# A change to a kernel

A Trainium2 kernel in raw Bass. Each change is traced through the code before it is run; then its result is given, and at the end why.

## The inputs

From the reference program:

~~~python
kernel_name = 'mk_gps_d1_gnn_r8_a6d8d4'
~~~

The reference program's inputs, by name, type and shape:

~~~text
x: float32 [6250, 256]
src: int32 [200000]
dst: int32 [200000]
L0_gnn_W: float32 [256, 256]
L0_gnn_b: float32 [256]
L0_gnn_prelu_a: float32 [256]
L0_mix_W_qkv: float32 [256, 384]
L0_mix_W_out: float32 [128, 256]
L0_mix_b_out: float32 [256]
L0_ffn_Wg: float32 [256, 8]
L0_ffn_bg: float32 [8]
L0_ffn_bias: float32 [8]
L0_ffn_W1: float32 [8, 256, 512]
L0_ffn_b1: float32 [8, 512]
L0_ffn_W2: float32 [8, 512, 256]
L0_ffn_b2: float32 [8, 256]
~~~

## The kernel

This version passes the check below. Parts that the changes do not touch are left out, as marked.

~~~python
from contextlib import ExitStack
import concourse.bass as bass
from concourse import mybir
F32 = mybir.dt.float32
BF16 = mybir.dt.bfloat16
I32 = mybir.dt.int32
U32 = mybir.dt.uint32
ALU = mybir.AluOpType
ACT = mybir.ActivationFunctionType
AX_X = mybir.AxisListType.X
P = 128
NODES, D = 6250, 256
EDGES = 200000
KC = D // P
HEADS, HEAD = 4, 32
HID = HEADS * HEAD
EXPERTS, EXPERT_DIM = 8, 512
FC = EXPERT_DIM // P
EPS = 1e-5
BLOCKS = -(-NODES // P)
LAST_ROWS = NODES - (BLOCKS - 1) * P
# ... lines 22 to 32 left out
PARTS = 3
# ... lines 34 to 37 left out
PER_GROUP = 2
ALL_GROUPS = TILES // GROUP
SLICE = 7
# ... lines 41 to 44 left out
SECTIONS = ALL_GROUPS // SLICE // SECTION
# ... lines 46 to 48 left out
BEFORE_COUNT = 18
AFTER_COUNT = 3
SPLIT = BEFORE_COUNT + 2 * SECTIONS + AFTER_COUNT
PER_SEVENTH = (BLOCKS - SPLIT) // 7
QUAD = 4
QUADS = (BLOCKS - 1) // QUAD
OFF_GRID = 1.0e6
def gps_layer(nc, x, src, dst, w_gnn, b_gnn, prelu_a, w_qkv, w_out, b_out, w_gate, b_gate, gate_bias,
              w1, b1, w2, b2, out, table, xnt):
    assert EDGES <= TILES * P and GROUPS == 4 and BLOCKS % 2 == 1
    with ExitStack() as ctx:
        def sb(name, shape, dt=F32):
            return ctx.enter_context(nc.sbuf_tensor(name, shape, dt))
        def sem(name):
            return ctx.enter_context(nc.semaphore(name))
        def wait(eng, semaphore, value):
            if isinstance(value, int) and value <= 0:
                return
            eng.wait_ge(semaphore, value)
        s_passed = {name: sem(f"s_passed_{name}") for name in ("act", "dve", "pool", "pe")}
        def passed(eng, name):
            eng.sem_inc(s_passed[name], 1)
# ... lines 71 to 119 left out
        x_all = acc_region[:, 0:BLOCKS * D].rearrange("p (b d) -> p b d", d=D)
# ... lines 121 to 127 left out
        assert 4 * D + SEVENTH * PARTS * D // 2 <= kv_at
        gathered = g_region[:, :].rearrange("p (t d) -> p t d", d=PARTS * D)
        base_bc = w_region[:, 2 * D:2 * D + COLS // GROUP]
        def words(at, n, dt=F32):
            return g_region[:, 2 * at:2 * (at + n)].bitcast(dt)
# ... lines 133 to 145 left out
        assert slot + COLS <= g_words - COLS
# ... lines 147 to 155 left out
        assert SECTIONS * STACK * REACH <= 2 * COLS and SECTIONS * REACH <= 512
# ... lines 157 to 159 left out
        group_at = GROUP * PARTS * D // 2
        hot_g = words(group_at, 2 * GROUP * P // 2).bitcast(BF16).rearrange("p (r t n) -> p r t n", r=2, t=GROUP)
        iota_n = words(group_at + GROUP * P, P)
        shifted = words(group_at + GROUP * P + P, 4 * GROUP)
        xt_buf = x_ld[:, :, :].rearrange("p r (k n) -> p r k n", k=KC)
        wgnn_sb = x2_t[:, :, :, :].rearrange("p r k n -> p r (k n)")
        hid_flat = hid_t[:, :, :, :].rearrange("p r f n -> p (r f n)")
        stat6 = hid_flat[:, 0:6 * BLOCKS].rearrange("p (b s) -> p b s", s=6)
        ln = hid_flat[:, 6 * BLOCKS:14 * BLOCKS].rearrange("p (r b) -> p r b", r=8)
        b1_rows = agg_t[0:EXPERTS * FC, 0, :]
        rows = xt_ld[:, :, :, :].rearrange("p r k n -> p (r k n)")[0:1, :]
        rows2 = h_ld[:, :, :, :].rearrange("p r k n -> p (r k n)").bitcast(F32)[0:1, 0:D + 2 * EXPERTS]
        exp_t = [acc[:, :, :].rearrange("p r d -> p (r d)"), hid_flat[:, 0:QUAD * P]]
        exp_n = [x2_t[:, :, :, :].rearrange("p r k n -> p (r k n)"), hid_flat[:, QUAD * P:2 * QUAD * P]]
        kmax7 = gate[:, 0, :]
        ctx_m, ctx_mt = tmp[:, 0:P], tmp[:, P:2 * P]
        ctx_w = xn2[:, :]
        wq_t = hid_t[:, 1, 0:KC, :]
        s_pad = sem("s_pad")
        s_edges = [sem("s_edges_src"), sem("s_edges_dst")]
        s_x = [sem(f"s_x{n}") for n in range(6)]
        s_w = sem("s_w")
        s_wb = sem("s_wb")
        s_split = sem("s_split")
        s_ident = sem("s_ident")
        s_const = sem("s_const")
        s_rawf = sem("s_rawf")
        s_turned = sem("s_turned")
        s_src = sem("s_src")
        s_dst = sem("s_dst")
        s_cast = sem("s_cast")
        s_base = sem("s_base")
        s_basebc = sem("s_basebc")
        s_var = sem("s_var")
        s_std = sem("s_std")
        s_ln = sem("s_ln")
        s_bn = sem("s_bn")
        s_bc = sem("s_bc")
        s_slice = sem("s_slice")
        s_counted = sem("s_counted")
        s_bccopied = sem("s_bccopied")
        s_deg = sem("s_deg")
        s_zeros = sem("s_zeros")
        s_xn = sem("s_xn")
        s_tr = sem("s_tr")
        s_xt = sem("s_xt")
        s_hv = sem("s_hv")
        s_kept = sem("s_kept")
        s_spill = [sem(f"s_spill{r}") for r in range(2)]
        ps_tr = [psum[0], psum[1]]
        ps_hv = [psum[2], psum[3]]
        ps_count = psum_all[0:STACK * LO, 4 * 512:4 * 512 + SECTIONS * HALF_BANK]
        assert STACK * REACH <= HALF_BANK and SECTIONS * HALF_BANK <= 4 * 512
        assert (BLOCKS - SPLIT) % 7 == 0
        X_LOADS = [(0, 4), (4, 12), (12, 24), (24, 36), (36, 48), (48, 49)]
        def over_blocks(eng, body, lo, hi):
            if lo == 0:
                body(0, 0)
                body(1, 1)
                lo = 2
            fours = (hi - lo) // 4
            if fours > 1:
                with eng.Fori(0, fours) as four:
                    for n in range(4):
                        body(four * 4 + (lo + n), (lo + n) % 2)
                lo += 4 * fours
            for b in range(lo, hi):
                body(b, b % 2)
        def row(ap):
            return ap.rearrange("p a d -> p (a d)")
        def at_least(b, n):
            return not isinstance(b, int) or b >= n
        def project_act(act):
            def scale(b, r):
                wait(act, s_tr, b - 1)
                passed(act, "act")
                act.activation(xn_buf[:, r, :], row(x_all[:, bass.ds(b, 1), :]), ACT.Identity,
                               scale=ln[:, 5, bass.ds(b, 1)], bias=ln[:, 6, bass.ds(b, 1)]).then_inc(s_xn, 1)
            def turned(b, r):
                act.wait_ge(s_tr, b + 1)
                wait(act, s_hv, b - 1)
# ... lines 241 to 250 stand in the diff
                act.copy(row(x_all[:, bass.ds(b, 1), :]), ps_hv[r][:, 0:D])
                act.copy(kv_all[:, bass.ds(b, 1), :, :].rearrange("p a r n -> p (a r n)"),
                         ps_hv[r][:, D:2 * D]).then_inc(s_kept, 1)
            def body(b, r):
# ... lines 255 to 264 stand in the diff
                wait(pe, s_kept, b - 1)
                for k in range(KC):
                    pe.matmul(ps_hv[r][:, 0:D], xt_buf[:, r, k, :], wgnn_sb[:, k, :],
                              start=(k == 0), stop=(k == KC - 1))
                for k in range(KC):
                    pe.matmul(ps_hv[r][:, D:D + P], xt_buf[:, r, k, :], wqkv_sb[:, k, 2 * HID:3 * HID],
                              start=(k == 0), stop=(k == KC - 1))
                for k in range(KC):
                    last = pe.matmul(ps_hv[r][:, D + P:D + 2 * P], wqkv_sb[:, k, HID:2 * HID],
                                     xt_buf[:, r, k, :], start=(k == 0), stop=(k == KC - 1))
                last.then_inc(s_hv, 1)
            def body(b, r):
                pe.wait_ge(s_xn, b + 1)
                wait(pe, s_xt, b - 1)
                for k in range(KC):
                    last = pe.transpose(ps_tr[r][:, k * P:(k + 1) * P], xn_buf[:, r, k * P:(k + 1) * P], ident[:])
                last.then_inc(s_tr, 1)
# ... lines 282 to 287 stand in the diff
                whole = (CHUNKS - 1) * P * P
                rest = FULL_TILES - (CHUNKS - 1) * P
                sp.wait_ge(s_pad, 3)
                for n, edges in ((1, dst), (0, src)):
                    raw = raw_i[:, n * COLS:(n + 1) * COLS].rearrange("t (c e) -> t c e", e=P)
                    sp.dma_start(raw[:, 0:CHUNKS - 1, :],
                                 edges[0:whole].rearrange("(c t e) -> t c e", t=P, e=P)).then_inc(s_edges[n], 16)
                    sp.dma_start(raw[0:rest, CHUNKS - 1, :],
# ... lines 296 to 304 stand in the diff
                sp.dma_start(x_all[0:LAST_ROWS, BLOCKS - 1, :], x[(BLOCKS - 1) * P:NODES, :]).then_inc(s_x[5], 16)
                sp.dma_start(wout_sb[:], w_out).then_inc(s_wb, 16)
                sp.dma_start(wgate_sb[:], w_gate.rearrange("(k p) d -> p k d", p=P)).then_inc(s_wb, 16)
                sp.dma_start(b1_rows, b1.rearrange("e (f n) -> (e f) n", n=P)).then_inc(s_wb, 16)
                sp.dma_start(b2_f, b2).then_inc(s_wb, 16)
                for to, bias in ((rows[:, 0:D], b_gnn), (rows[:, D:2 * D], prelu_a), (rows2[:, 0:D], b_out),
                                 (rows2[:, D:D + EXPERTS], b_gate),
                                 (rows2[:, D + EXPERTS:D + 2 * EXPERTS], gate_bias)):
                    sp.dma_start(to, bias.rearrange("(a n) -> a n", a=1)).then_inc(s_wb, 16)
                sp.wait_ge(s_split, 5)
                for i in range(PARTS):
                    for j in range(PARTS):
                        at = (i * PARTS + j) * EXPERTS
                        sp.dma_start(b2_parts[at:at + EXPERTS, :], b2_split[:, j, :]).then_inc(s_wb, 16)
                sp.wait_ge(s_wb, (9 + PAIRS_OF_PARTS) * 16)
            @block.gpsimd
            def _(pool):
                last = (CHUNKS - 1) * P
                pool.memset(raw_i[:, last:COLS], 0).then_inc(s_pad, 1)
                pool.memset(raw_i[:, COLS + last:2 * COLS], -1).then_inc(s_pad, 1)
                pool.memset(x_all[:, BLOCKS - 1, :], 0.0).then_inc(s_pad, 1)
                pool.memset(eps_sb[:], EPS).then_inc(s_const, 1)
                pool.memset(ones[:], 1.0).then_inc(s_const, 1)
                pool.memset(ident[:], 0.0).then_inc(s_ident, 1)
                pool.wait_ge(s_ident, 1)
                pool.affine_select(out=ident[:], in_=ident[:], compare_op=ALU.not_equal, fill=1.0, base=0,
                                   pattern=[[-1, P]], channel_multiplier=1).then_inc(s_ident, 1)
                pool.iota(iota_w[:], [[1, WINDOW]], base=0, channel_multiplier=0,
                          allow_small_or_imprecise_dtypes=True).then_inc(s_const, 1)
                pool.memset(small[0:1, 256:258], 0.0).then_inc(s_const, 1)
                pool.iota(ramp, [[PER_GROUP, COLS // GROUP], [0, GROUP]], base=-PER_GROUP, channel_multiplier=0,
# ... lines 336 to 341 stand in the diff
                for n in (1, 0):
                    pe.wait_ge(s_rawf, 2 - n)
                    for c in range(CHUNKS):
                        last = pe.transpose(psum[4 * n + c // 4][:, c % 4 * P:(c % 4 + 1) * P],
                                            raw_f[:, n * COLS + c * P:n * COLS + (c + 1) * P], ident[:])
                    last.then_inc(s_turned, 1)
                pe.wait_ge(s_src, 1)
                pe.wait_ge(s_dst, 1)
                pe.wait_ge(s_w, 2 * 16)
                body, products = project_pe(pe)
                over_blocks(pe, body, 0, 6)
                pe.wait_ge(s_base, 1)
                pe.wait_ge(s_const, 6)
                pe.matmul(psum[7][:, 0:COLS // GROUP], ones[0:1, :], small[0:1, 0:COLS // GROUP],
                          start=True, stop=True).then_inc(s_basebc, 1)
                over_blocks(pe, body, 6, 8)
                pe.wait_ge(s_wb, 9 * 16)
                pe.matmul(psum[5][:, 0:2 * D], ones[0:1, :], rows, start=True, stop=True)
# ... lines 360 to 366 left out
                over_blocks(pe, body, 8, BEFORE_COUNT)
# ... lines 368 to 374 left out
                def slice_(section, i, r):
                    pe.wait_ge(s_slice, section * SECTION + (i + 1))
                    area = ps_count[:, bass.ds(section * HALF_BANK, STACK * REACH)].rearrange(
                        "p (t c) -> p t c", t=STACK)
                    for g in range(SLICE):
                        at = (i * SLICE + g) * PER_GROUP
                        for t in range(g * GROUP, (g + 1) * GROUP, STACK):
                            last = pe.matmul(area[:, :, at:at + HI],
# ... lines 383 to 387 left out
                with pe.Fori(0, SECTIONS) as section:
                    for i in range(SECTION):
                        slice_(section, i, i % 2)
                        if i % 2 == 1:
                            body(section * 2 + (BEFORE_COUNT + i // 2), i // 2)
                zeros(False).then_inc(s_counted, 1)
                over_blocks(pe, body, SPLIT - AFTER_COUNT, SPLIT)
                pe.wait_ge(s_deg, 1)
                for h in range(P // LO):
                    pe.matmul(psum[5][:, 0:BLOCKS], select[:, h, :],
                              deg_lo[:, PER_GROUP:PER_GROUP + DEG_COLS].rearrange(
                                  "p (b h) -> p b h", h=P // LO)[:, :, h],
                              start=(h == 0), stop=(h == P // LO - 1))
                pe.matmul(psum[6][:, 0:1], ones[0:STACK * LO, :], flag[0:STACK * LO, 0:1], start=True, stop=True)
                pe.matmul(psum[6][:, 1:2], ones[0:1, :], flag[0:1, 2:3], start=True, stop=True)
                pe.matmul(psum[6][:, 2:3], ones[:], flag[:, 3:4], start=True, stop=True).then_inc(s_deg, 1)
            @block.scalar
            def _(act):
                act.wait_ge(s_turned, 2)
                for b in range(4):
                    m = min(512, COLS - 512 * b)
# ... lines 409 to 415 stand in the diff
                    act.activation(ln[:, 4, lo:hi], ln[:, 3, lo:hi], ACT.Sqrt, bias=eps_sb[:, 0:1]).then_inc(s_std, 1)
                roots(0)
                act.wait_ge(s_ln, 1)
                over_blocks(act, body, 0, 2)
                roots(1)
                over_blocks(act, body, 2, 4)
                act.wait_ge(s_ln, 2)
                over_blocks(act, body, 4, 8)
                for n in range(2, 6):
                    roots(n)
                act.wait_ge(s_basebc, 1)
                act.copy(base_bc, psum[7][:, 0:COLS // GROUP]).then_inc(s_bccopied, 1)
                act.wait_ge(s_bc, 1)
                act.copy(bgnn_bc[:], psum[5][:, 0:D])
                act.copy(prelu_bc[:], psum[5][:, D:2 * D])
                act.copy(bout_bc[:], psum[6][:, 0:D])
                act.copy(b1_t[:], psum[6][:, D:D + EXPERTS * FC])
                act.copy(gate_bc[:], psum[6][:, 3 * P:3 * P + EXPERTS]).then_inc(s_bccopied, 1)
                act.wait_ge(s_ln, 6)
                over_blocks(act, body, 8, SPLIT)
            @block.vector
            def _(dve):
                chain = [0]
                def link(ins):
                    chain[0] += 1
                    ins.then_inc(s_bn, 1)
# ... lines 442 to 454 stand in the diff
                    chain[0] += hi - lo
                    dve.wait_ge(s_bn, chain[0])
                    st = lambda m: stat6[:, lo:hi, m]
                    to = lambda m: ln[:, m, lo:hi]
                    link(dve.tensor_tensor(to(0), st(1), st(4), ALU.add))
                    link(dve.tensor_scalar(to(0), to(0), 0.5, None, ALU.mult))
                    link(dve.tensor_tensor(to(1), st(1), st(4), ALU.subtract))
                    link(dve.tensor_scalar(to(1), to(1), 0.5, None, ALU.mult))
                    link(dve.tensor_tensor(to(1), to(1), to(1), ALU.mult))
                    link(dve.tensor_tensor(to(2), st(2), st(5), ALU.add))
                    dve.scalar_tensor_tensor(out=to(3), in0=to(2), scalar=1.0 / D, in1=to(1),
                                             op0=ALU.mult, op1=ALU.add).then_inc(s_var, 1)
                def norms(n):
                    lo, hi = X_LOADS[n]
                    dve.wait_ge(s_std, n + 1)
                    link(dve.reciprocal(ln[:, 5, lo:hi], ln[:, 4, lo:hi]))
                    dve.scalar_tensor_tensor(out=ln[:, 6, lo:hi], in0=ln[:, 0, lo:hi], scalar=-1.0,
                                             in1=ln[:, 5, lo:hi], op0=ALU.mult, op1=ALU.mult).then_inc(s_ln, 1)
                dve.memset(hid_zero, 0.0).then_inc(s_zeros, 1)
                dve.wait_ge(s_const, 6)
                for n in (1, 0):
                    dve.wait_ge(s_edges[n], 3 * 16)
                    dve.tensor_copy(raw_f[:, n * COLS:(n + 1) * COLS],
                                    raw_i[:, n * COLS:(n + 1) * COLS]).then_inc(s_rawf, 1)
                variances(0)
                dve.wait_ge(s_turned, 1)
                for b in range(4):
                    m = min(512, COLS - 512 * b)
                    last = dve.tensor_copy(dst_t[:, 512 * b:512 * b + m], psum[4 + b][:, 0:m])
                last.then_inc(s_dst, 1)
                norms(0)
                variances(1)
                dve.wait_ge(s_dst, 1)
                first = small.bitcast(I32)[0:1, 0:COLS // GROUP]
                link(dve.tensor_copy(first, dst_t[0:1, :].rearrange("p (g t) -> p g t", t=GROUP)[:, :, 0]))
                link(dve.tensor_scalar(base[:], first, -LO, None, ALU.bitwise_and))
                dve.tensor_copy(small[0:1, 0:COLS // GROUP], base[:]).then_inc(s_base, 1)
# ... lines 492 to 504 stand in the diff
                    for digit, hot, width in ((digit_lo, hot_lo, LO), (digit_hi, hot_hi, HI)):
                        tiles = digit[:, bass.ds(n * (SLICE * GROUP), SLICE * GROUP)]
                        last = dve.tensor_tensor(
                            hot[:, r, :, :],
                            iota_w[:, 0:width].unsqueeze(1).to_broadcast([P, SLICE * GROUP, width]),
                            tiles.unsqueeze(2).to_broadcast([P, SLICE * GROUP, width]), ALU.is_equal)
                    last.then_inc(s_slice, 1)
                for r in range(2):
                    slice_(r, r, True)
                dve.wait_ge(s_bccopied, 1)
                groups = "p (g t) -> p g t"
                link(dve.tensor_tensor(rel[:].rearrange(groups, t=GROUP), dst_t.rearrange(groups, t=GROUP),
                                       base_bc.unsqueeze(2).to_broadcast(
                                           [P, COLS // GROUP, GROUP]), ALU.subtract))
                span = small[:, 480:488]
                dve.tensor_reduce(span[:, 0:1], rel[:, 0:FULL_TILES], AX_X, ALU.min)
                link(dve.tensor_reduce(span[:, 1:2], rel[:, 0:FULL_TILES], AX_X, ALU.max))
# ... lines 522 to 537 left out
                def part(ins):
# ... lines 539 to 541 left out
                part(dve.tensor_copy(b2_split[:, 0, :], b2_f))
                part(dve.tensor_tensor(b2_rest, b2_f, b2_split[:, 0, :], ALU.subtract))
                part(dve.tensor_copy(b2_split[:, 1, :], b2_rest))
                part(dve.tensor_tensor(b2_rest, b2_rest, b2_split[:, 1, :], ALU.subtract))
                part(dve.tensor_copy(b2_split[:, 2, :], b2_rest))
# ... lines 547 to 549 left out
                with dve.Fori(1, ALL_GROUPS // SLICE // 2) as pair:
# ... lines 551 to 582 left out
        with nc.Block() as block:
# ... lines 584 to 588 left out
            def _(dve):
                dve.wait_ge(r_iota, 1)
                with dve.If(dve.value_load(flag_i[0:1, 0:1], min_val=0, max_val=1) > 0):
                    dve.tensor_scalar(rel[:], rel[:], OFF_GRID, None, ALU.subtract)
                    with dve.Fori(0, ALL_GROUPS) as g:
                        as_i = lambda n: shifted[:, n * GROUP:(n + 1) * GROUP].bitcast(I32)
                        dve.tensor_copy(as_i(0), dst_t[:, bass.ds(g * GROUP, GROUP)]).then_inc(r_digit, 1)
# ... lines 596 to 608 left out
            def _(pe):
                with pe.If(pe.value_load(flag_i[0:1, 0:1], min_val=0, max_val=1) > 0):
                    pe.matmul(hist[:, 0:BLOCKS], hid_zero[:, 0:P], hid_zero[:, 0:BLOCKS], start=True, stop=False,
                              skip_group_check=True)
                    with pe.Fori(0, ALL_GROUPS) as g:
# ... lines 614 to 627 left out
        def over_sevenths(eng, body):
            for n in range(SEVENTH):
                body(0, n, n, n % 2)
            with eng.Fori(0, (7 - 1) // 2) as pair:
                for half in range(2):
                    for n in range(SEVENTH):
                        c = pair * 2 + (1 + half)
                        body(c, n, c * SEVENTH + n, (1 + half + n) % 2)
        with nc.Block() as block:
            @block.vector
            def _(dve):
# ... lines 639 to 643 left out
                def body(c, n, b, r):
                    if n == 0 and at_least(c, 1):
                        dve.tensor_reduce(kmax7[:, bass.ds(c - 1, 1)],
                                          kv_all[:, bass.ds((c - 1) * SEVENTH, SEVENTH), 1, :],
                                          mybir.AxisListType.XY, ALU.max)
                    dve.wait_ge(s_hi, b + 1)
                    wait(dve, s_low, b - (SEVENTH - 1))
                    dve.scalar_tensor_tensor(out=rest_buf[:, n, :], in0=row(x_all[:, bass.ds(b, 1), :]),
                                             scalar=dinv[:, bass.ds(b, 1)], in1=parts[:, n, 0, :],
                                             op0=ALU.mult, op1=ALU.subtract).then_inc(s_rest, 1)
                    if n > 0:
                        second_part(n - 1, b - 1)
                    if n == SEVENTH - 1:
                        second_part(n, b)
                over_sevenths(dve, body)
                last = BLOCKS - 1
                dve.tensor_reduce(kmax7[:, 6:7], kv_all[:, last - SEVENTH + 1:last, 1, :],
                                  mybir.AxisListType.XY, ALU.max)
                dve.tensor_reduce(kmax7[:, 7:8], kv_all[:, last, 1, 0:LAST_ROWS], AX_X, ALU.max
                                  ).then_inc(s_dinv, 1)
                dve.wait_ge(s_dinv, 2)
                dve.tensor_reduce(kmax[:, 1:2], kmax7, AX_X, ALU.max).then_inc(s_dinv, 1)
                dve.wait_ge(s_dinv, 3)
                dve.tensor_scalar(kmax[:, 0:1], kmax[:, 1:2], -1.0, None, ALU.mult)
            @block.gpsimd
            def _(pool):
                def body(c, n, b, r):
                    pool.wait_ge(s_mid, b + 1)
                    pool.tensor_tensor(parts[:, n, 2, :], rest_buf[:, n, :], parts[:, n, 1, :],
                                       ALU.subtract).then_inc(s_low, 1)
                over_sevenths(pool, body)
            @block.sync
            def _(sp):
                def store(c, n, b, r):
# ... lines 678 to 688 stand in the diff
                    if at_least(c, 1):
                        act.wait_ge(s_table[n], c * 16)
                    passed(act, "act")
                    act.activation(parts[:, n, 0, :], row(x_all[:, bass.ds(c * SEVENTH + n, 1), :]), ACT.Copy,
                                   scale=dinv[:, bass.ds(c * SEVENTH + n, 1)]).then_inc(s_hi, 1)
                def seventh(c, parity):
                    last = isinstance(c, int) and c == 6
                    for n in range(PER_SEVENTH):
                        b, r = c * PER_SEVENTH + (SPLIT + n), (SPLIT + parity * PER_SEVENTH + n) % 2
                        body(b, r)
                        first_part(c, 3 * n)
                        first_part(c, 3 * n + 1)
                        if not last or n == 0:
# ... lines 702 to 708 stand in the diff
                    first_part(c, 6)
                seventh(0, 0)
                with act.Fori(0, 2) as pair:
                    for half in range(2):
                        seventh(pair * 2 + (1 + half), (1 + half) % 2)
                seventh(5, 1)
                seventh(6, 0)
            @block.tensor
            def _(pe):
                body, products = project_pe(pe)
                over_blocks(pe, body, SPLIT, BLOCKS)
                products(BLOCKS - 1, 0)
        s_zero = sem("s_zero")
        def table_is_stored(eng):
            for n in range(SEVENTH):
                eng.wait_ge(s_table[n], 16 * 7)
        g_idx = sem("g_idx")
# ... lines 726 to 731 left out
        with nc.Block() as block:
            @block.vector
            def _(dve):
                with dve.If(dve.value_load(flag_i[0:1, 0:1], min_val=0, max_val=1) > 0):
# ... lines 736 to 738 left out
                    with dve.Fori(0, ALL_GROUPS) as g:
                        dve.tensor_copy(index[:, 0:GROUP], src_t[:, bass.ds(g * GROUP, GROUP)]).then_inc(g_idx, 1)
                        dve.tensor_copy(moved, dst_t[:, bass.ds(g * GROUP, GROUP)]).then_inc(g_shift, 1)
                        with dve.Fori(0, BLOCKS) as b:
# ... lines 743 to 749 left out
                            dve.tensor_tensor(acc_t[:, :, bass.ds(b * P, P)], acc_t[:, :, bass.ds(b * P, P)],
# ... lines 751 to 753 left out
            def _(pool):
                with pool.If(pool.value_load(flag_i[0:1, 0:1], min_val=0, max_val=1) > 0):
                    table_is_stored(pool)
                    with pool.Fori(0, ALL_GROUPS) as g:
                        pool.wait_ge(g_idx, g + 1)
                        passed(pool, "pool")
                        for t in range(GROUP):
                            pool.indirect_dma_start(
                                out=gathered[:, t, :], out_offset=None, in_=table[:, :],
                                in_offset=bass.IndirectOffsetOnAxis(ap=index[:, t:t + 1], axis=0)
                            ).then_inc(g_in, 16)
            @block.tensor
            def _(pe):
                with pe.If(pe.value_load(flag_i[0:1, 0:1], min_val=0, max_val=1) > 0):
                    with pe.Fori(0, ALL_GROUPS) as g:
                        pe.wait_ge(g_in, (g + 1) * (16 * GROUP))
                        passed(pe, "pe")
                        with pe.Fori(0, BLOCKS) as b:
                            pe.wait_ge(g_hot, g * BLOCKS + b + 1)
                            for c in range(KC):
                                for n in range(PARTS * GROUP):
                                    t, part = n // PARTS, n % PARTS
                                    at = part * D + c * P
                                    last = pe.matmul(ps_gen[:, c, :], gathered[:, t, at:at + P],
# ... lines 778 to 829 left out
        def over_steps(eng, body):
# ... lines 831 to 834 left out
            with eng.Fori(0, PAIRS - 1) as pair:
# ... lines 836 to 840 left out
        with nc.Block() as block:
            @block.sync
            def _(sp):
                def load_w1(e):
                    sp.dma_start(w1_sb[:, e, :, :], w1[e].rearrange("(k p) f -> p k f", p=P)).then_inc(s_w1[e], 16)
                def load_w2(e):
                    sp.dma_start(w2_sb[:, e, :, :], w2[e].rearrange("(f p) d -> p f d", p=P)).then_inc(s_w2[e], 16)
                def load(b, r, n):
                    wait(sp, s_res, (b - 1) * RES_OPS)
                    at = b * P
                    sp.dma_start(x_ld[0:n, r, :], x[bass.ds(at, n), :]).then_inc(s_ld[r], 16)
                    sp.dma_start(xt_ld[:, r, :, :].rearrange("p k n -> p (k n)"),
                                 xnt[bass.ds(b, 1), :, :].rearrange("a p n -> (a p) n")).then_inc(s_ld[r], 16)
                    sp.dma_start(h_ld[:, r, :, :].rearrange("p k d -> p (k d)"), table[bass.ds(at, P), :]).then_inc(s_ld[r], 16)
                def store(b, r, n):
                    sp.wait_ge(s_out, EXPERTS * (b + 1))
                    sp.dma_start(out[bass.ds(b * P, n), :], acc[0:n, r, :]).then_inc(s_store[r], 16)
                def body(s, r, agg, experts, stage):
                    if agg:
                        load(s, r, LAST_ROWS if isinstance(s, int) and s == BLOCKS - 1 else P)
                    if isinstance(s, int) and s == 0:
                        for e in range(2 * EXPERTS):
                            over = (e + 1) * FC * D - kv_at
                            if over > 0:
                                sp.wait_ge(s_exp_used, min(-(-over // (QUAD * 2 * P)), QUADS + 1))
                            if e < EXPERTS:
                                load_w1(e)
                            else:
                                load_w2(e - EXPERTS)
                    if experts:
                        last = isinstance(s, int) and s == BLOCKS + 1
                        store(s - 2, r, LAST_ROWS if last else P)
                sp.wait_ge(s_spill[0], 16 * (BLOCKS // 2 + 1))
                sp.wait_ge(s_spill[1], 16 * (BLOCKS // 2))
                table_is_stored(sp)
                over_steps(sp, body)
                sp.wait_ge(s_store[0], 16 * (BLOCKS // 2 + 1))
                sp.wait_ge(s_store[1], 16 * (BLOCKS // 2))
            @block.gpsimd
            def _(pool):
                table_is_stored(pool)
                with pool.Fori(0, BLOCKS) as s:
                    for q in range(GROUPS):
                        pool.wait_ge(s_idx, s * GROUPS + (q + 1))
                        passed(pool, "pool")
                        for t in range(q * GROUP, (q + 1) * GROUP):
                            pool.indirect_dma_start(
                                out=gathered[:, t, :], out_offset=None, in_=table[:, :],
                                in_offset=bass.IndirectOffsetOnAxis(ap=index[:, t:t + 1], axis=0)
                            ).then_inc(s_gath[q], 16)
            @block.scalar
            def _(act):
                def body(s, r, agg, experts, stage):
                    b, rb = s - 1, 1 - r
                    def relu(e):
                        if not experts:
                            return
                        at = (s - 2) * EXPERTS + e
                        act.wait_ge(s_h1, at + 1)
                        wait(act, s_h2, at - 1)
# ... lines 901 to 904 left out
                    if isinstance(s, int) and s == 0:
                        def exps(n, r):
                            act.activation(exp_t[r].rearrange("p (b n) -> p b n", n=P),
                                           kv_all[:, bass.ds(n * QUAD, QUAD), 1, :], ACT.Exp,
# ... lines 909 to 911 left out
                        with act.Fori(1, QUADS // 2) as pair:
# ... lines 913 to 917 left out
                        act.activation(exp_t[0][:, 0:LAST_ROWS], kv_all[:, BLOCKS - 1, 1, 0:LAST_ROWS], ACT.Exp,
# ... lines 919 to 929 left out
                    if stage:
# ... lines 931 to 933 left out
                        act.copy(agg_t[:], acc_t[:, :, bass.ds(b * P, P)]).then_inc(s_aggt, 1)
# ... lines 935 to 951 left out
            def _(dve):
                def one_hot(s, q):
                    tiles = rel[:, bass.ds(s * STEP_TILES + q * GROUP, GROUP)]
# ... lines 955 to 958 left out
                def fetch(s, q):
                    dve.tensor_copy(index[:, q * GROUP:(q + 1) * GROUP],
                                    src_t[:, bass.ds(s * STEP_TILES + q * GROUP, GROUP)]).then_inc(s_idx, 1)
                def add(s, q):
                    g = s * GROUPS + q
                    at = dve.value_load(base[0:1, bass.ds(g, 1)], min_val=0, max_val=NODES - 1)
# ... lines 965 to 968 left out
                    window = acc_t[:, :, bass.ds(at, WINDOW)]
# ... lines 970 to 974 left out
                def body(s, r, agg, experts, stage):
# ... lines 976 to 978 left out
                    def combine(e):
                        if not experts:
                            return
                        at = (s - 2) * EXPERTS + e
                        dve.wait_ge(s_h2, at + 1)
                        wait(dve, s_out, at)
# ... lines 985 to 1004 left out
                    if stage:
# ... lines 1006 to 1018 left out
                        dve.scalar_tensor_tensor(out=t1, in0=t0, scalar=dinv[:, bass.ds(b, 1)], in1=bgnn_bc[:],
# ... lines 1020 to 1096 left out
                def attention_sums(third):
# ... lines 1098 to 1101 left out
                    lo = third * (QUADS // 6)
                    if third == 0:
                        quad(0, 0)
                        quad(1, 1)
                        lo = 1
                    with dve.Fori(lo, (third + 1) * (QUADS // 6)) as pair:
                        for r in range(2):
                            quad(pair * 2 + r, r)
                    if third == 2:
                        quad(QUADS, 0, LAST_ROWS, P)
                def attention_matrix():
# ... lines 1113 to 1116 left out
                    for h in range(HEADS):
                        at = slice(h * HEAD, (h + 1) * HEAD)
                        last = dve.tensor_scalar(ctx_m[at, at], ps_y[0][at, at], flag[at, 3:4], HEAD ** -0.5,
# ... lines 1120 to 1136 left out
            def _(pe):
                def attention_sums(third):
# ... lines 1139 to 1145 left out
                    def products(n, r, rows_of=(P,) * QUAD):
                        pe.wait_ge(s_exp_n, n + 1)
                        first, final = isinstance(n, int) and n == 0, isinstance(n, int) and n == QUADS
                        for j, m in enumerate(rows_of):
                            e = exp_n[r][0:m, j * P:(j + 1) * P]
                            pe.matmul(ps_y[0][:, 0:P], e, row(kv_all[0:m, bass.ds(n * QUAD + j, 1), 0, :]),
# ... lines 1152 to 1155 left out
                    lo = third * (QUADS // 6)
                    if third == 0:
# ... lines 1158 to 1160 left out
                        lo = 1
                    with pe.Fori(lo, (third + 1) * (QUADS // 6)) as pair:
# ... lines 1163 to 1165 left out
                    if third == 2:
                        turn(QUADS, 0, (LAST_ROWS,))
                        products(QUADS - 1, 1)
                        products(QUADS, 0, (LAST_ROWS,))
# ... lines 1170 to 1183 left out
                def body(s, r, agg, experts, stage):
                    b, rb = s - 1, 1 - r
                    def aggregate(q):
# ... lines 1187 to 1192 left out
                        for c in range(KC):
                            for n in range(PARTS * GROUP):
                                t, at = n // PARTS, n % PARTS * D + c * P
                                last = pe.matmul(ps_agg[q % 2][:, c * WINDOW:(c + 1) * WINDOW],
                                                 gathered[:, q * GROUP + t, at:at + P], hot_w[:, q % 2, t, :],
                                                 start=(n == 0), stop=(n == PARTS * GROUP - 1))
                        last.then_inc(s_agg, 1)
                    def up(e):
                        at = (s - 2) * EXPERTS + e
                        wait(pe, s_relu, at - 1)
# ... lines 1203 to 1210 left out
                    def down(e):
                        at = (s - 2) * EXPERTS + e
                        pe.wait_ge(s_relu, at + 1)
                        wait(pe, s_out, at - 1)
# ... lines 1215 to 1267 left out
                    for e in range(EXPERTS):
# ... lines 1269 to 1272 left out
                        for piece in after.get(e, ()):
                            if stage or piece not in work:
                                piece()
# ... lines 1276 to 1279 left out
def kernel(**inputs):
# ... lines 1281 to 1286 left out
    for name in _INS:
        a = _np.ascontiguousarray(inputs[name])
        arrays[f"in_{name}"] = a
        args.append(nc.dram_tensor(f"in_{name}", a.shape, _mybir.dt.from_np(a.dtype), kind="ExternalInput").ap())
    f32 = _mybir.dt.float32
    args.append(nc.dram_tensor("out_0", (NODES, D), f32, kind="ExternalOutput").ap())
    args.append(nc.dram_tensor("table", (BLOCKS * P, PARTS * D), _mybir.dt.bfloat16, kind="Internal").ap())
    args.append(nc.dram_tensor("xnt", (BLOCKS, P, D), f32, kind="Internal").ap())
# ... lines 1295 to 1297 left out
~~~

## The check

Each version is built for the chip and then run in the instruction-level simulator with its race detector on. The run must end, and the outputs must be finite and agree with the reference within bounds. A version can fail by a data race, a semaphore race, a deadlock, NaN or inf, wrong values, a read of memory that it has not written, or a refusal by the build. The simulator fills memory that was never written with NaN and refuses most reads of bytes that still belong to an earlier tile.

## Change 1, to the kernel above

~~~diff
--- before.py
+++ after.py
@@ -241,10 +241,6 @@
                 if at_least(b, 2):
                     act.wait_ge(s_spill[r], (b - r) * 8)
                 act.copy(xt_buf[:, r, :, :].rearrange("p k n -> p (k n)"), ps_tr[r][:, 0:D]).then_inc(s_xt, 1)
-            def spill(b, r):
-                act.wait_ge(s_xt, b + 1)
-                act.dma_start(xnt[bass.ds(b, 1), :, :].rearrange("a p n -> (a p) n"),
-                              xt_buf[:, r, :, :].rearrange("p k n -> p (k n)")).then_inc(s_spill[r], 16)
             def keep(b, r):
                 act.wait_ge(s_hv, b + 1)
                 passed(act, "act")
@@ -255,10 +251,9 @@
                 scale(b, r)
                 if at_least(b, 1):
                     turned(b - 1, 1 - r)
-                    spill(b - 1, 1 - r)
                 if at_least(b, 2):
                     keep(b - 2, r)
-            return body, turned, spill, keep
+            return body, turned, keep
         def project_pe(pe):
             def products(b, r):
                 pe.wait_ge(s_xt, b + 1)
@@ -282,6 +277,10 @@
                 if at_least(b, 1):
                     products(b - 1, 1 - r)
             return body, products
+        def spill(eng, b, r):
+            eng.wait_ge(s_xt, b + 1)
+            eng.dma_start(xnt[bass.ds(b, 1), :, :].rearrange("a p n -> (a p) n"),
+                          xt_buf[:, r, :, :].rearrange("p k n -> p (k n)")).then_inc(s_spill[r], 16)
         with nc.Block() as block:
             @block.sync
             def _(sp):
@@ -296,9 +295,14 @@
                                  edges[whole:FULL_TILES * P].rearrange("(t e) -> t e", e=P)).then_inc(s_edges[n], 16)
                     sp.dma_start(raw[rest:rest + 1, CHUNKS - 1, 0:LAST_EDGES],
                                  edges[FULL_TILES * P:EDGES].rearrange("(a e) -> a e", a=1)).then_inc(s_edges[n], 16)
+                under_way = []
                 for n, (lo, hi) in enumerate(X_LOADS[:-1]):
-                    sp.dma_start(x_all[:, lo:hi, :],
-                                 x[lo * P:hi * P, :].rearrange("(b p) d -> p b d", p=P)).then_inc(s_x[n], 16)
+                    for at in range(lo, hi, 4):
+                        if len(under_way) >= 2:
+                            sp.wait_ge(*under_way.pop(0))
+                        sp.dma_start(x_all[:, at:at + 4, :], x[at * P:(at + 4) * P, :].rearrange(
+                            "(b p) d -> p b d", p=P)).then_inc(s_x[n], 16)
+                        under_way.append((s_x[n], 16 * ((at - lo) // 4 + 1)))
                     if n == 0:
                         sp.dma_start(wgnn_sb, w_gnn.rearrange("(k p) d -> p k d", p=P)).then_inc(s_w, 16)
                         sp.dma_start(wqkv_sb[:], w_qkv.rearrange("(k p) d -> p k d", p=P)).then_inc(s_w, 16)
@@ -336,6 +340,7 @@
                           allow_small_or_imprecise_dtypes=True).then_inc(s_const, 1)
                 pool.iota(small[0:1, 258:258 + ALL_GROUPS], [[P, BLOCKS], [0, GROUPS]], base=0,
                           channel_multiplier=0, allow_small_or_imprecise_dtypes=True).then_inc(s_const, 1)
+                over_blocks(pool, lambda b, r: spill(pool, b, r), 0, SPLIT - 1)
             @block.tensor
             def _(pe):
                 pe.wait_ge(s_ident, 2)
@@ -409,7 +414,7 @@
                     last = act.copy(src_t[:, 512 * b:512 * b + m], psum[b][:, 0:m])
                 last.then_inc(s_src, 1)
                 act.wait_ge(s_const, 6)
-                body, turned, spill, keep = project_act(act)
+                body, turned, keep = project_act(act)
                 def roots(n):
                     lo, hi = X_LOADS[n]
                     act.wait_ge(s_var, n + 1)
@@ -442,13 +447,13 @@
                     dve.wait_ge(s_bn, chain[0])
                 def variances(n):
                     lo, hi = X_LOADS[n]
-                    dve.wait_ge(s_x[n], 16)
+                    dve.wait_ge(s_x[n], 16 * -(-(hi - lo) // 4))
                     moments = lambda b: dve.bn_stats(row(stat6[:, bass.ds(b, 1), :]),
                                                      row(x_all[:, bass.ds(b, 1), :])).then_inc(s_bn, 1)
                     if hi - lo > 4:
-                        with dve.Fori(0, (hi - lo) // 4) as four:
-                            for j in range(4):
-                                moments(four * 4 + (lo + j))
+                        with dve.Fori(0, 2) as part:
+                            for j in range((hi - lo) // 2):
+                                moments(part * ((hi - lo) // 2) + (lo + j))
                     else:
                         for b in range(lo, hi):
                             moments(b)
@@ -492,13 +497,13 @@
                 norms(1)
                 for n in range(2, 6):
                     variances(n)
+                for n in range(2, 6):
+                    norms(n)
                 dve.wait_ge(s_turned, 2)
                 link(dve.tensor_copy(whole_i, dst_t))
                 dve.tensor_scalar(digit_lo, whole_i, LO - 1, None, ALU.bitwise_and)
                 link(dve.tensor_scalar(digit_i, whole_i, 4, None, ALU.arith_shift_right))
                 link(dve.tensor_tensor(digit_hi, digit_i, ramp, ALU.subtract))
-                for n in range(2, 6):
-                    norms(n)
                 def slice_(n, r, first):
                     if not first:
                         dve.wait_ge(s_counted, n - 1)
@@ -678,11 +683,17 @@
                     sp.wait_ge(s_low, b + 1)
                     sp.dma_start(table[bass.ds(b * P, P), :],
                                  parts[:, n, :, :].rearrange("p r d -> p (r d)")).then_inc(s_table[n], 16)
-                over_sevenths(sp, store)
+                def body(c, n, b, r):
+                    store(c, n, b, r)
+                    if n in (2, 5):
+                        m = SPLIT - 1 + (n == 5)
+                        spill(sp, c * PER_SEVENTH + m, m % 2)
+                over_sevenths(sp, body)
+                spill(sp, BLOCKS - 1, 0)
             @block.scalar
             def _(act):
                 act.activation(dinv[:], dinv[:], ACT.Sqrt).then_inc(s_root, 1)
-                body, turned, spill, keep = project_act(act)
+                body, turned, keep = project_act(act)
                 act.wait_ge(s_dinv, 1)
                 def first_part(c, n):
                     act.wait_ge(s_kept, c * SEVENTH + (n + 1))
@@ -702,7 +713,6 @@
                             first_part(c, 3 * n + 2)
                     if last:
                         turned(BLOCKS - 1, 0)
-                        spill(BLOCKS - 1, 0)
                         keep(BLOCKS - 2, 1)
                         first_part(c, 5)
                         keep(BLOCKS - 1, 0)
~~~

### Trace

1. The hunks in order:
- `project_act` loses `spill`. Its `body` keeps `scale`, `turned` and `keep`. Touches `xt_buf`, `xnt`, `s_spill`, `s_xt`.
- A shared `spill(eng, b, r)` is defined before the first Block.
- The x loads are cut into pieces of four blocks with an `under_way` throttle on `s_x[n]`.
- Pool gains spills 0 to `SPLIT - 2` after its iotas.
- The two unpackings of `project_act` lose a name.
- `variances` waits a larger `s_x[n]` and loops twice over half the range.
- `norms(2..5)` move before the digit work.
- SP in the table Block issues the remaining spills between stores, and ACT's last spill goes.

2. Constants. `NODES` 6250 gives `BLOCKS` 49 and `LAST_ROWS` 106. The PE section loop, with `SPLIT = 21 + 2 * SECTIONS` and `(BLOCKS - SPLIT) % 7 == 0`, gives `SECTIONS` 7, `SPLIT` 35 and `PER_SEVENTH` 2. PE blocks are then 0–17, 18–31 and 32–34.

3. Spill coverage on Pool. Before, ACT bodies 0..34 spilled 0..33. Now `over_blocks(pool, ..., 0, SPLIT - 1)` runs 0 and 1, then eight trips of four for 2..33. Trip 0 has b = 2,3,4,5 with r = 0,1,0,1; trip 7 ends at 33 with r = 1. The set and the parity match.

4. Can Pool read `xt_buf[r]` early, or ACT overwrite it? `eng.wait_ge(s_xt, b + 1)` follows the ACT copy that increments `s_xt`. The overwrite in `turned(b)` waits `s_spill[r] >= (b - r) * 8`: b = 2 needs 16 (spill 0), b = 33 needs 256 (sixteen odd spills 1..31). Each wait asks for every spill yet issued on that parity, since spill b itself needs `s_xt` at b + 1. No two spills of one parity are in flight together, so moving from Pool to SP mixes no increments. The source and target are the same tiles as before and involve no transpose, so both the Pool and SP queues may carry them.

5. Pool's place in block one: its only earlier wait is `s_ident` at 1, from its own memset. Nothing Pool owes others (`s_pad`, `s_const`, `s_ident`) comes after the spills. ACT turning block 2 waits on spill 0, which waits on `s_xt` 1. No cycle.

6. SP in the table Block. Trip c spills 34 + 2c after store n = 2 and 35 + 2c after store n = 5. c = 0 gives 34, 35; c = 3 gives 40, 41; c = 6 gives 46, 47; then 48 with r = 0. The totals are 25 even and 24 odd, matching the final waits `16 * (BLOCKS // 2 + 1)` and `16 * (BLOCKS // 2)`.

7. Does that order deadlock with ACT? ACT in seventh c turns 34 + 2c first, needing spill 32 + 2c, which for c >= 1 stands after store (c-1, 2). That store needs `s_low` for n = 2, whose `second_part` runs in DVE's n = 3 step, after `s_hi` for n = 3, issued in the previous seventh. Turning 35 + 2c needs spill 33 + 2c, after store (c-1, 5), which needs `s_hi` for n = 6, also already issued by `first_part(c, 6)`.

8. The tight end: at c = 6 ACT issues parts 0..4, then `turned(48, 0)` waits `s_spill[0] >= 384`, so spill 46. It stands behind store (6, 2), `s_low` 45, DVE's step for b = 45 and `s_hi` 46. Part n = 3 gives `s_hi` 46 before the wait. Spill 46 itself needs `s_xt` 47, already given. The cycle does not form, and spills 47 and 48 block nothing ACT awaits.

9. `variances`. n = 1: wait 32, two trips of four, blocks 4..7 and 8..11. n = 3: wait 48, two trips of six, 24..29 and 30..35. n = 5: `-(-1 // 4)` is 1, wait 16. `chain[0] += hi - lo` still equals the increments. DVE waits each group's full total, so its reads of `x_all` are covered.

10. `norms(2..5)` earlier: they wait on `s_std` 3..6 from ACT's `roots`, behind ACT blocks 4..7. Those need `s_ln` 2 from `norms(1)` and PE blocks up to 6, which need `s_base`, produced by DVE before this point. PE's `s_wb` wait comes after block 7. No digit result is needed there. The later digit links still complete before the slices. Closed.

11. The throttle on SP, run by hand. at = 0: issue, record (s_x0, 16). at = 4: list length 1, issue, record (s_x1, 16). at = 8: wait s_x0 >= 16, issue, record (s_x1, 32). at = 12: wait s_x1 >= 16 while the loads at 4 and 8 are both outstanding and both increment `s_x[1]`.

12. What can meet that 16? Either load. The Trainium skill's DMA page says a DMA posts its 16 as separate engine completions, that two DMAs in flight sharing a semaphore can fill a partial count together, and that completion is not FIFO per issuing engine. So 16 may come from 8's load, or a mix. Issue order on SP does not settle it.

13. It repeats: at = 20 waits s_x2 >= 16 with loads 12 and 16 not known complete; at = 24 waits s_x2 >= 32 with 16 and 20 outstanding. The same follows for s_x3 and s_x4. Does another wait order the two loads? SP's pops are the only one between them, and it waited only on s_x0. The printed passing waits on grouped loads (`s_edges` 3 * 16, `s_w` 2 * 16, `s_wb` 9 * 16) ask for whole group totals; these partial waits do not.

14. Does it also damage data? The target slices are disjoint and DVE waits totals, so values would be right; the wait only throttles. The ambiguity is in the semaphore itself.

15. Weighing. The spill move, its counts and its deadlock chains close. The one open place is the partial `s_x[n]` wait with two unordered DMAs on one semaphore, a wait different increments can meet, first reached at at = 12 on every schedule. What remains uncertain is whether the detector treats same-queue DMAs as ordered. The forecast is a semaphore race.

Verdict before the run: it fails with a semaphore race (chance of passing: 35 in 100).

### Result

The version failed with a semaphore race.

~~~text
SemaphoreRace: SP (I-66) waits for semaphore $108 s_x1 >= 16, which can be met by SP (I-62) (incremented it to 16) and also by SP (I-64) (incremented it to 32): on hardware the wait may pass after either.
~~~

## Trying a fix

Steps 11 to 13 found it: I-62 and I-64 are the loads at 4 and 8, and SP's I-66 is the wait for `s_x1` >= 16 before the load at 12. Alternating two semaphores by piece keeps the throttle and separates neighbouring loads.

~~~diff
--- before.py
+++ after.py
@@ -302,6 +302,6 @@
                             sp.wait_ge(*under_way.pop(0))
                         sp.dma_start(x_all[:, at:at + 4, :], x[at * P:(at + 4) * P, :].rearrange(
-                            "(b p) d -> p b d", p=P)).then_inc(s_x[n], 16)
-                        under_way.append((s_x[n], 16 * ((at - lo) // 4 + 1)))
+                            "(b p) d -> p b d", p=P)).then_inc(s_x[at // 4 % 2], 16)
+                        under_way.append((s_x[at // 4 % 2], 16 * (at // 8 + 1)))
                     if n == 0:
                         sp.dma_start(wgnn_sb, w_gnn.rearrange("(k p) d -> p k d", p=P)).then_inc(s_w, 16)
@@ -448,5 +448,9 @@
                 def variances(n):
                     lo, hi = X_LOADS[n]
-                    dve.wait_ge(s_x[n], 16 * -(-(hi - lo) // 4))
+                    if n == 5:
+                        dve.wait_ge(s_x[5], 16)
+                    else:
+                        dve.wait_ge(s_x[0], 16 * ((hi + 4) // 8))
+                        wait(dve, s_x[1], 16 * (hi // 8))
                     moments = lambda b: dve.bn_stats(row(stat6[:, bass.ds(b, 1), :]),
                                                      row(x_all[:, bass.ds(b, 1), :])).then_inc(s_bn, 1)
~~~

Before each load SP waits for the load two pieces back, the last one issued on the same semaphore, so neither semaphore has two DMAs in flight. DVE's counts for n = 0 to 4 are (1, 0), (2, 1), (3, 3), (5, 4) and (6, 6) loads; later increments are ordered after the counted ones. Block 48 keeps `s_x[5]`. The risk is a left-out use of `s_x`, or a second fault in the moved spills, whose chains closed in the trace. Chance of passing: 82 in 100.

The patched version stopped with an error in the simulator.

~~~text
RuntimeError: Attempt to update semaphore #140 s_spill0 but it's being used by a software dma
~~~

### A second try, on top of the first

The race on `s_x1` is gone, and a fault that it hid now shows. The message says that #140 `s_spill0` is updated while a software DMA is using it. In block one `over_blocks(pool, ...)` gives `s_spill[0]` its increments from Pool, software-generated DMAs, for spills 0 to 32. In the table Block SP, a hardware queue, starts spill 34 on the same semaphore. Step 4's values are ordered, but its conclusion that the two engines' increments may share the semaphore does not hold in the simulator. `s_spill[1]` has the same slip from 35. One kind of issuer per semaphore that a software DMA uses is required. Keeping Pool throughout leaves the totals unchanged and the spills off ACT; new SP semaphores would split ACT's waits and the final ones.

~~~diff
--- before.py
+++ after.py
@@ -681,5 +681,9 @@
                     pool.tensor_tensor(parts[:, n, 2, :], rest_buf[:, n, :], parts[:, n, 1, :],
                                        ALU.subtract).then_inc(s_low, 1)
+                    if n in (2, 5):
+                        m = SPLIT - 1 + (n == 5)
+                        spill(pool, c * PER_SEVENTH + m, m % 2)
                 over_sevenths(pool, body)
+                spill(pool, BLOCKS - 1, 0)
             @block.sync
             def _(sp):
@@ -688,11 +692,5 @@
                     sp.dma_start(table[bass.ds(b * P, P), :],
                                  parts[:, n, :, :].rearrange("p r d -> p (r d)")).then_inc(s_table[n], 16)
-                def body(c, n, b, r):
-                    store(c, n, b, r)
-                    if n in (2, 5):
-                        m = SPLIT - 1 + (n == 5)
-                        spill(sp, c * PER_SEVENTH + m, m % 2)
-                over_sevenths(sp, body)
-                spill(sp, BLOCKS - 1, 0)
+                over_sevenths(sp, store)
             @block.scalar
             def _(act):
~~~

Pool now issues every spill, 25 even and 24 odd, so neither semaphore changes kind. After parts 2 and 5 of a seventh, ACT has already turned the block to be spilled, so Pool's `s_xt` wait should not hold back `s_low`. At c = 6, spill 46 needs `s_hi` 46 at most, given before ACT turns block 48. The left-out source of `s_mid` likely follows that chain. A further fault hidden in later blocks is the remaining risk. Chance of passing: 80 in 100.

The patched version passed the check.

The pass confirms the two patches together; it was not run on a chip. The alternating semaphores cure the race for the check and keep two loads in flight. The second patch cures the mixed issuers and gives up SP's share of the spills, but they stay off ACT. The second forecast's `s_mid` chain was a guess at left-out lines. No run tested the earlier `norms` or the new `variances` loops alone.

## Why change 1 failed

The race message states its own rule: a wait may not be meetable by either of two increments. The Trainium skill's DMA page gives the ground: completion is not FIFO per issuing engine. Before the change each `s_x[n]` served one load.

The second message shows another rule of the simulator: a semaphore that a software DMA uses refuses an update from elsewhere, here from an SP DMA, even where waits keep the increments apart in time. Before the change ACT issued every spill, so `s_spill` had one kind of issuer.

A chip can pass the first wait early, but it only paces SP. The pieces write disjoint slices of `x_all`, and the failing `variances` waited for each group's full total, so by the code no value is harmed; that is not run.

On a chip. Only the checker objects to this; by the code and the pages no harm to the result on a chip follows (not run).

The trace in hindsight. Steps 11 and 12 decided the first fault, and both hold.

Step 4 is false where it says that "moving from Pool to SP mixes no increments". Either queue may carry a spill, but not on one semaphore here. Its waits do keep the increments apart in time, but the simulator refused SP's update of a semaphore that Pool's software DMAs use. The patched version leaves every spill to Pool.

Step 7 is false where it says `s_hi` for n = 6 was "also already issued by `first_part(c, 6)`". That call follows both turns of seventh c; the one meant is `first_part(c - 1, 6)`. Its no-deadlock finding stands by the code.

Step 15 is false where it says that the spill move closes and that the partial `s_x[n]` wait is "the one open place". The deadlock chains and the counts close, but the shared `s_spill` semaphores were a second fault.

The first result settles step 15's doubt about the detector: the checker does not treat these two DMAs from SP as ordered in their increments of one semaphore. Step 14's claim that only pacing suffers holds by the code.

To carry over. When one DMA is cut into throttled pieces, check every wait for a partial total: if a later piece on the same semaphore is ordered neither after that wait nor after the completion of the pieces it counts, that wait is ambiguous, even where the final reader waits for the full total. In the first patch DVE's partial waits are safe although a later piece may be in flight, because SP issues that piece only after it has waited for the earlier one on the same semaphore. When DMAs move to other engines, check also that no semaphore is shared by Pool's software DMAs and another engine's DMAs.
